# Reworked staging and splitting of the pair-kernel weights, with earlier field splits and a later bank copy

A Trainium2 kernel in raw Bass, reviewed for correctness before it was run.

## The reference

~~~python
import numpy as np
import jax
import jax.numpy as jnp
def _softmax(x, axis=-1):
    return jax.nn.softmax(x, axis=axis)
def _gelu(x):
    return jax.nn.gelu(x, approximate=True)
def _silu(x):
    return jax.nn.silu(x)
def _sigmoid(x):
    return jax.nn.sigmoid(x)
def _layernorm(x, axis=-1, eps=1e-05):
    m = jnp.mean(x, axis=axis, keepdims=True)
    v = jnp.var(x, axis=axis, keepdims=True)
    return (x - m) / jnp.sqrt(v + eps)
def _scatter_add(tgt, idx, src, axis=0):
    return tgt.at[idx].add(src)
def _segment_sum(src, seg, n):
    return jax.ops.segment_sum(src, seg, n)
kernel_name = 'mk_dlrm_tower_d1_rec_r8_ef8a60'
def setup_inputs(seed: int=0):
    np.random.seed(seed)
    _w = jnp.asarray
    def _rec_inputs():
        import jax
        import jax.numpy as jnp
        _tk = jax.random.key(seed)
        dense_ctx = jax.random.normal(jax.random.fold_in(_tk, 190), (2048, 16), jnp.float32)
        ids = jnp.stack([jax.random.randint(jax.random.fold_in(_tk, 200 + f), (2048,), 0, v, jnp.int32) for f, v in enumerate([125000, 12500, 12500, 1250, 1250, 125000, 12500, 12500, 1000, 125000, 12500, 12500, 1000, 1000, 1250, 12500, 1000, 12500, 1250, 1000, 1000, 1250, 1000, 1250, 1000, 1250, 1000, 1000, 1000, 1250, 1250, 1000])], axis=1)
        tbl_0 = 0.05 * jax.random.normal(jax.random.fold_in(_tk, 500 + 0), (125000, 64), jnp.float32)
        tbl_1 = 0.05 * jax.random.normal(jax.random.fold_in(_tk, 500 + 1), (12500, 64), jnp.float32)
        tbl_2 = 0.05 * jax.random.normal(jax.random.fold_in(_tk, 500 + 2), (12500, 64), jnp.float32)
        tbl_3 = 0.05 * jax.random.normal(jax.random.fold_in(_tk, 500 + 3), (1250, 64), jnp.float32)
        tbl_4 = 0.05 * jax.random.normal(jax.random.fold_in(_tk, 500 + 4), (1250, 64), jnp.float32)
        tbl_5 = 0.05 * jax.random.normal(jax.random.fold_in(_tk, 500 + 5), (125000, 64), jnp.float32)
        tbl_6 = 0.05 * jax.random.normal(jax.random.fold_in(_tk, 500 + 6), (12500, 64), jnp.float32)
        tbl_7 = 0.05 * jax.random.normal(jax.random.fold_in(_tk, 500 + 7), (12500, 64), jnp.float32)
        tbl_8 = 0.05 * jax.random.normal(jax.random.fold_in(_tk, 500 + 8), (1000, 64), jnp.float32)
        tbl_9 = 0.05 * jax.random.normal(jax.random.fold_in(_tk, 500 + 9), (125000, 64), jnp.float32)
        tbl_10 = 0.05 * jax.random.normal(jax.random.fold_in(_tk, 500 + 10), (12500, 64), jnp.float32)
        tbl_11 = 0.05 * jax.random.normal(jax.random.fold_in(_tk, 500 + 11), (12500, 64), jnp.float32)
        tbl_12 = 0.05 * jax.random.normal(jax.random.fold_in(_tk, 500 + 12), (1000, 64), jnp.float32)
        tbl_13 = 0.05 * jax.random.normal(jax.random.fold_in(_tk, 500 + 13), (1000, 64), jnp.float32)
        tbl_14 = 0.05 * jax.random.normal(jax.random.fold_in(_tk, 500 + 14), (1250, 64), jnp.float32)
        tbl_15 = 0.05 * jax.random.normal(jax.random.fold_in(_tk, 500 + 15), (12500, 64), jnp.float32)
        tbl_16 = 0.05 * jax.random.normal(jax.random.fold_in(_tk, 500 + 16), (1000, 64), jnp.float32)
        tbl_17 = 0.05 * jax.random.normal(jax.random.fold_in(_tk, 500 + 17), (12500, 64), jnp.float32)
        tbl_18 = 0.05 * jax.random.normal(jax.random.fold_in(_tk, 500 + 18), (1250, 64), jnp.float32)
        tbl_19 = 0.05 * jax.random.normal(jax.random.fold_in(_tk, 500 + 19), (1000, 64), jnp.float32)
        tbl_20 = 0.05 * jax.random.normal(jax.random.fold_in(_tk, 500 + 20), (1000, 64), jnp.float32)
        tbl_21 = 0.05 * jax.random.normal(jax.random.fold_in(_tk, 500 + 21), (1250, 64), jnp.float32)
        tbl_22 = 0.05 * jax.random.normal(jax.random.fold_in(_tk, 500 + 22), (1000, 64), jnp.float32)
        tbl_23 = 0.05 * jax.random.normal(jax.random.fold_in(_tk, 500 + 23), (1250, 64), jnp.float32)
        tbl_24 = 0.05 * jax.random.normal(jax.random.fold_in(_tk, 500 + 24), (1000, 64), jnp.float32)
        tbl_25 = 0.05 * jax.random.normal(jax.random.fold_in(_tk, 500 + 25), (1250, 64), jnp.float32)
        tbl_26 = 0.05 * jax.random.normal(jax.random.fold_in(_tk, 500 + 26), (1000, 64), jnp.float32)
        tbl_27 = 0.05 * jax.random.normal(jax.random.fold_in(_tk, 500 + 27), (1000, 64), jnp.float32)
        tbl_28 = 0.05 * jax.random.normal(jax.random.fold_in(_tk, 500 + 28), (1000, 64), jnp.float32)
        tbl_29 = 0.05 * jax.random.normal(jax.random.fold_in(_tk, 500 + 29), (1250, 64), jnp.float32)
        tbl_30 = 0.05 * jax.random.normal(jax.random.fold_in(_tk, 500 + 30), (1250, 64), jnp.float32)
        tbl_31 = 0.05 * jax.random.normal(jax.random.fold_in(_tk, 500 + 31), (1000, 64), jnp.float32)
        _rk = jax.random.fold_in(_tk, 7)
        W_top1 = 0.0441942 * jax.random.normal(jax.random.fold_in(_tk, 801), (512, 512), jnp.float32)
        W_top2 = 0.0441942 * jax.random.normal(jax.random.fold_in(_tk, 802), (512, 256), jnp.float32)
        W_top3 = 0.0625 * jax.random.normal(jax.random.fold_in(_tk, 803), (256, 1), jnp.float32)
        b_top1 = jnp.zeros((512,), jnp.float32)
        b_top2 = jnp.zeros((256,), jnp.float32)
        return (dense_ctx, ids, tbl_0, tbl_1, tbl_2, tbl_3, tbl_4, tbl_5, tbl_6, tbl_7, tbl_8, tbl_9, tbl_10, tbl_11, tbl_12, tbl_13, tbl_14, tbl_15, tbl_16, tbl_17, tbl_18, tbl_19, tbl_20, tbl_21, tbl_22, tbl_23, tbl_24, tbl_25, tbl_26, tbl_27, tbl_28, tbl_29, tbl_30, tbl_31, W_top1, b_top1, W_top2, b_top2, W_top3)
    dense_ctx, ids, tbl_0, tbl_1, tbl_2, tbl_3, tbl_4, tbl_5, tbl_6, tbl_7, tbl_8, tbl_9, tbl_10, tbl_11, tbl_12, tbl_13, tbl_14, tbl_15, tbl_16, tbl_17, tbl_18, tbl_19, tbl_20, tbl_21, tbl_22, tbl_23, tbl_24, tbl_25, tbl_26, tbl_27, tbl_28, tbl_29, tbl_30, tbl_31, W_top1, b_top1, W_top2, b_top2, W_top3 = _rec_inputs()
    def _L0_rec_setup():
        import jax, jax.numpy as jnp
        import numpy as np
        B, F, E = (512, 32, 64)
        P = F * (F - 1) // 2
        key = jax.random.key(seed)
        k1, k2 = jax.random.split(key)
        x = jax.random.normal(k1, (B, F, E), dtype=jnp.float32)
        kernel = jax.random.normal(k2, (E, P, E), dtype=jnp.float32) * 0.05
        return {'x': x, 'kernel': kernel}
    _L0_rec_all = _L0_rec_setup()
    _L0_rec_in = {k: v for k, v in _L0_rec_all.items() if k in ('kernel',)}
    del _L0_rec_all
    return {'dense_ctx': dense_ctx, 'ids': ids, 'tbl_0': tbl_0, 'tbl_1': tbl_1, 'tbl_2': tbl_2, 'tbl_3': tbl_3, 'tbl_4': tbl_4, 'tbl_5': tbl_5, 'tbl_6': tbl_6, 'tbl_7': tbl_7, 'tbl_8': tbl_8, 'tbl_9': tbl_9, 'tbl_10': tbl_10, 'tbl_11': tbl_11, 'tbl_12': tbl_12, 'tbl_13': tbl_13, 'tbl_14': tbl_14, 'tbl_15': tbl_15, 'tbl_16': tbl_16, 'tbl_17': tbl_17, 'tbl_18': tbl_18, 'tbl_19': tbl_19, 'tbl_20': tbl_20, 'tbl_21': tbl_21, 'tbl_22': tbl_22, 'tbl_23': tbl_23, 'tbl_24': tbl_24, 'tbl_25': tbl_25, 'tbl_26': tbl_26, 'tbl_27': tbl_27, 'tbl_28': tbl_28, 'tbl_29': tbl_29, 'tbl_30': tbl_30, 'tbl_31': tbl_31, 'W_top1': W_top1, 'b_top1': b_top1, 'W_top2': W_top2, 'b_top2': b_top2, 'W_top3': W_top3, 'L0_rec_kernel': _L0_rec_in['kernel']}
def reference(dense_ctx, ids, tbl_0, tbl_1, tbl_2, tbl_3, tbl_4, tbl_5, tbl_6, tbl_7, tbl_8, tbl_9, tbl_10, tbl_11, tbl_12, tbl_13, tbl_14, tbl_15, tbl_16, tbl_17, tbl_18, tbl_19, tbl_20, tbl_21, tbl_22, tbl_23, tbl_24, tbl_25, tbl_26, tbl_27, tbl_28, tbl_29, tbl_30, tbl_31, W_top1, b_top1, W_top2, b_top2, W_top3, L0_rec_kernel):
    import jax
    import jax.numpy as jnp
    def _L0_rec_ref(x, kernel):
        import jax, jax.numpy as jnp
        import numpy as np
        B, F, E = (512, 32, 64)
        P = F * (F - 1) // 2
        nf = x.shape[1]
        row_idx, col_idx = np.triu_indices(nf, k=1)
        p = x[:, row_idx, :]
        q = x[:, col_idx, :]
        kp = jnp.einsum('bpe,fpe,bpf->bp', p, kernel, q)
        return kp
    e = jnp.stack([tbl_0[ids[:, 0]], tbl_1[ids[:, 1]], tbl_2[ids[:, 2]], tbl_3[ids[:, 3]], tbl_4[ids[:, 4]], tbl_5[ids[:, 5]], tbl_6[ids[:, 6]], tbl_7[ids[:, 7]], tbl_8[ids[:, 8]], tbl_9[ids[:, 9]], tbl_10[ids[:, 10]], tbl_11[ids[:, 11]], tbl_12[ids[:, 12]], tbl_13[ids[:, 13]], tbl_14[ids[:, 14]], tbl_15[ids[:, 15]], tbl_16[ids[:, 16]], tbl_17[ids[:, 17]], tbl_18[ids[:, 18]], tbl_19[ids[:, 19]], tbl_20[ids[:, 20]], tbl_21[ids[:, 21]], tbl_22[ids[:, 22]], tbl_23[ids[:, 23]], tbl_24[ids[:, 24]], tbl_25[ids[:, 25]], tbl_26[ids[:, 26]], tbl_27[ids[:, 27]], tbl_28[ids[:, 28]], tbl_29[ids[:, 29]], tbl_30[ids[:, 30]], tbl_31[ids[:, 31]]], axis=1)
    z = _L0_rec_ref(e, L0_rec_kernel)
    z = z.reshape(z.shape[0], -1)
    h = jnp.concatenate([z, dense_ctx], axis=1)
    h = jnp.maximum(h @ W_top1 + b_top1, 0.0)
    h = jnp.maximum(h @ W_top2 + b_top2, 0.0)
    y = h @ W_top3
    return y
_drawn_inputs = setup_inputs
def setup_inputs(seed=0):
    import zlib
    import numpy as np
    out = dict(_drawn_inputs(seed))
    spreads = {'b_top1': (0.0, 0.1), 'b_top2': (0.0, 0.1)}
    factors = {'tbl_0': 6.413,
     'tbl_1': 5.931,
     'tbl_2': 5.79,
     'tbl_3': 5.841,
     'tbl_4': 4.74,
     'tbl_5': 6.029,
     'tbl_6': 5.631,
     'tbl_7': 5.011,
     'tbl_8': 5.646,
     'tbl_9': 5.807,
     'tbl_10': 5.564,
     'tbl_11': 5.427,
     'tbl_12': 5.258,
     'tbl_13': 5.173,
     'tbl_14': 5.735,
     'tbl_15': 5.652,
     'tbl_16': 5.334,
     'tbl_17': 5.952,
     'tbl_18': 5.013,
     'tbl_19': 5.405,
     'tbl_20': 5.226,
     'tbl_21': 5.622,
     'tbl_22': 5.976,
     'tbl_23': 5.897,
     'tbl_24': 5.938,
     'tbl_25': 5.478,
     'tbl_26': 5.614,
     'tbl_27': 5.534,
     'tbl_28': 5.855,
     'tbl_29': 5.589,
     'tbl_30': 5.66,
     'tbl_31': 6.04}
    for name, (base, spread) in spreads.items():
        noise = np.random.default_rng([zlib.crc32(name.encode()), seed]).standard_normal(out[name].shape)
        drawn = base * np.exp(spread * noise) if base else spread * noise
        out[name] = jnp.asarray(drawn.astype(out[name].dtype))
    for name, factor in factors.items():
        out[name] = (out[name] * factor).astype(out[name].dtype)
    return out
~~~

## The kernel before

This version passed the check below.

~~~python
from contextlib import ExitStack
import concourse.bass as bass
from concourse import mybir
F32 = mybir.dt.float32
F32R = mybir.dt.float32r
I32 = mybir.dt.int32
ALU = mybir.AluOpType
ACT = mybir.ActivationFunctionType
B, F, E = 2048, 32, 64
DENSE, H1, H2 = 16, 512, 256
P = 128
N = 512
CHUNKS = B // N
TILES = N // P
LEFT = F // 4
X_SLOTS = F // 2 - 1
L_SLOT = X_SLOTS
def group_list():
    groups = []
    for j in range(2, F):
        if j % 4 == 3:
            groups.append(("left", j, j // 4))
        groups += [("pair", j, k) for k in range(j // 2)]
    return groups
def slot_of(group):
    kind, _, k = group
    return k if kind == "pair" else L_SLOT
def field_pairs(group):
    kind, j, k = group
    if kind == "pair":
        return (2 * k, j), (2 * k + 1, j)
    return (4 * k, 4 * k + 1), (4 * k + 2, 4 * k + 3)
def moving_fields(group):
    kind, j, k = group
    return (j,) if kind == "pair" else (4 * k + 1, 4 * k + 3)
GROUPS = group_list()
DUOS = len(GROUPS) // 2
QUADS = len(GROUPS) // 4
DUO = [sorted(GROUPS[2 * d:2 * d + 2], key=slot_of) for d in range(DUOS)]
REGULAR = [g for g in GROUPS if g[0] == "pair"]
Z_QUADS = P // 8
Z_BANKS = -(-QUADS // Z_QUADS)
SUM_ROWS = 2 * (QUADS - (Z_BANKS - 1) * Z_QUADS)
LEFT_COLS = LEFT * 3 * E
PIECE = 1024
PIECES = len(GROUPS) * 2 * E // PIECE
PIECES_AHEAD = 8
HIGH_SLOT = X_SLOTS - 2 * PIECE // N
FIRST_BORROWED_FIELD = 2 * HIGH_SLOT
ROWS_RING = 8
HALF_RING = 4
def kernel_piece(group):
    return 0 if group[0] == "left" else 1 + REGULAR.index(group) * 2 * E // PIECE
def duos_where(test):
    return [d for d in range(DUOS) if any(test(g) for g in DUO[d])]
FIRST_DUO = {j: duos_where(lambda g: j in (g[1],))[0] for j in range(2, F)}
LAST_MOVING = {j: duos_where(lambda g: j in moving_fields(g))[-1] for j in range(1, F)}
LAST_READ = {s: duos_where(lambda g: g[0] == "pair" and slot_of(g) == s)[-1] for s in range(X_SLOTS)}
LEFT_DUO = {m: duos_where(lambda g: g[0] == "left" and g[2] == m)[0] for m in range(LEFT)}
PIECES_BY = {j: min(PIECES, -(-PIECES * (j + 1) // (FIRST_BORROWED_FIELD - 2))) for j in range(F)}
NEXT_TURN = {FIRST_DUO[F - 2]: 0, FIRST_DUO[F - 1]: 1, FIRST_DUO[F - 1] + 4: 2, FIRST_DUO[F - 1] + 6: 3}
NEXT_SPLIT = {FIRST_DUO[F - 1] // 2 * 2 + 6: 1}
def split_before():
    at = {}
    for j in range(4, F):
        early, late = FIRST_DUO[j - 2] + 2, FIRST_DUO[j]
        at[j] = early + early % 2 if early + early % 2 <= late else min(early, late)
    return at
SPLIT_BEFORE = split_before()
COPY_BEFORE = {kb: DUO[2 * (Z_QUADS * (kb + 1) + 1)][-1][1] + 3 for kb in range(Z_BANKS - 1)}
def z_rows():
    rows, dense = [], 0
    for kb in range(Z_BANKS):
        for r in range(P):
            column_tile, s, half = r // 32, r % 32 // 2, r % 2
            quad = kb * Z_QUADS + s
            if quad < QUADS:
                group = DUO[2 * quad + column_tile // 2][column_tile % 2]
                rows.append(field_pairs(group)[half])
            else:
                rows.append(dense)
                dense += 1
    return rows
def dlrm_tower(nc, ids, tables, pair_kernel, dense, w1, b1, w2, b2, w3, z_dram, out):
    with ExitStack() as ctx:
        def psum(name, shape):
            return ctx.enter_context(nc.psum_tensor(name, shape, F32))
        def sem(name):
            return ctx.enter_context(nc.semaphore(name))
        place = [-(-nc.sbuf_base // 32) * 32]
        def sb(name, shape, dt, at=place):
            width = 4
            for s in shape[1:]:
                width *= s
            t = nc.alloc_sbuf_tensor_at(name, shape, dt, offset=at[0])
            at[0] += -(-width // 32) * 32
            return t
        kernel_at = place[0]
        k_left = sb("k_left", [P, LEFT, 3, E], F32R)
        freed = [place[0]]
        k_reg = sb("k_reg", [P, len(REGULAR), 2 * E], F32R)
        loaded_left = nc.alloc_sbuf_tensor_at("loaded_left", [P, LEFT, 3, E], F32, offset=kernel_at)
        loaded_reg = [nc.alloc_sbuf_tensor_at(f"loaded_reg{i}", [P, 8, 2 * E], F32, offset=freed[0] + i * 4 * PIECE)
                      for i in range(PIECES - 1)]
        multiplier = sb("multiplier", [P, X_SLOTS + 1, N], F32)
        rows = sb("rows", [P, ROWS_RING, TILES, E], F32)
        doubled = sb("doubled", [P, TILES, 2, E], F32)
        halves = sb("halves", [P, HALF_RING, 2, N], F32R)
        products = sb("products", [P, 4, 2, N], F32)
        sums = sb("sums", [P, N], F32)
        idx = sb("idx", [P, TILES, F], I32)
        identity = sb("identity", [P, P], F32)
        selector = sb("selector", [P, 62], F32)
        w1_sb = sb("w1_sb", [P, 4, H1], F32, freed)
        w2_sb = sb("w2_sb", [P, 4, H2], F32, freed)
        w3_sb = sb("w3_sb", [P, 2], F32, freed)
        b1_sb = sb("b1_sb", [P, 4], F32, freed)
        b2_sb = sb("b2_sb", [P, 2], F32, freed)
        z_sb = sb("z_sb", [P, CHUNKS, Z_BANKS, N], F32, freed)
        h1_sb = sb("h1_sb", [P, 2, 4, N], F32, freed)
        h2_sb = sb("h2_sb", [P, 2, 2, N], F32, freed)
        y_sb = sb("y_sb", [1, B], F32, freed)
        freed_groups = -(-(freed[0] - kernel_at - 4 * LEFT_COLS) // (4 * 2 * E))
        freed_duo = FIRST_DUO[REGULAR[freed_groups][1] + 1]
        y_ps = [psum(f"y_ps{i}", [P, 2, N]) for i in range(2)]
        sum_ps = [psum(f"sum_ps{i}", [P, N]) for i in range(2)]
        turned = [psum(f"turned{i}", [P, N]) for i in range(2)]
        ids_landed = sem("ids_landed")
        rows_landed = [sem(f"rows_landed{i}") for i in range(ROWS_RING)]
        rows_doubled = sem("rows_doubled")
        pool_passed = sem("pool_passed")
        identity_cleared = sem("identity_cleared")
        identity_made = sem("identity_made")
        selector_cleared = sem("selector_cleared")
        selector_made = sem("selector_made")
        zeros_made = sem("zeros_made")
        kernel_landed = [sem(f"kernel_landed{i}") for i in range(PIECES_AHEAD)]
        kernel_high = sem("kernel_high")
        kernel_split = sem("kernel_split")
        field_turned = sem("field_turned")
        field_stored = sem("field_stored")
        field_split = sem("field_split")
        duo_ready = sem("duo_ready")
        duo_multiplied = sem("duo_multiplied")
        quad_summed = sem("quad_summed")
        bank_copied = sem("bank_copied")
        bank_spilled = sem("bank_spilled")
        dense_placed = sem("dense_placed")
        weights_landed = sem("weights_landed")
        z_landed = [sem(f"z_landed{c}") for c in range(CHUNKS)]
        h1_ready = sem("h1_ready")
        h1_kept = sem("h1_kept")
        h2_ready = sem("h2_ready")
        h2_kept = sem("h2_kept")
        y_ready = sem("y_ready")
        y_kept = sem("y_kept")
        out_written = sem("out_written")
        SPILLED = (Z_BANKS - 1 + 4) * 16
        def loaded(p, lo, hi):
            if p == 0:
                return loaded_left[lo:hi, :, 0:3:2, :]
            return loaded_reg[p - 1][lo:hi].rearrange("p g (b e) -> p g b e", e=E)
        def kept(p, lo, hi):
            if p == 0:
                return k_left[lo:hi, :, 0:3:2, :]
            return k_reg[lo:hi, (p - 1) * 8:p * 8, :].rearrange("p g (b e) -> p g b e", e=E)
        def high_beside(p):
            at = HIGH_SLOT + p % 2 * 2
            return multiplier[E:P, at:at + 2, :].rearrange("p s n -> p (s n)").rearrange("p (g b e) -> p g b e", b=2, e=E)
        block = ctx.enter_context(nc.Block())
        @block.gpsimd
        def _(pool):
            nc.gpsimd.memset(identity[:], 0.0).then_inc(identity_cleared, 1)
            pool.wait_ge(identity_cleared, 1)
            nc.gpsimd.affine_select(out=identity[:], in_=identity[:], compare_op=ALU.not_equal, fill=1.0, base=0,
                                    pattern=[[-1, P]], channel_multiplier=1).then_inc(identity_made, 1)
            def gather(c, first):
                if not first:
                    for s in range(ROWS_RING):
                        pool.wait_ge(rows_landed[s], c * (F // ROWS_RING) * TILES * 16)
                        pool.sem_inc(pool_passed, 1)
                src = ids[:, 0] if first else ids[:, bass.ds(c, 1)].rearrange("p o t f -> p (o t) f")
                pool.dma_start(idx[:], src).then_inc(ids_landed, 16)
                pool.wait_ge(ids_landed, c * 16 + 16)
                pool.sem_inc(pool_passed, 1)
                for j in range(F):
                    if not first or j >= ROWS_RING:
                        pool.wait_ge(rows_doubled, c * F + (j - ROWS_RING + 1))
                        pool.sem_inc(pool_passed, 1)
                    for t in range(TILES):
                        pool.indirect_dma_start(rows[:, j % ROWS_RING, t, :], None, tables[j],
                                                bass.IndirectOffsetOnAxis(ap=idx[:, t, j:j + 1], axis=0)
                                                ).then_inc(rows_landed[j % ROWS_RING], 16)
            gather(0, True)
            with pool.Fori(1, CHUNKS) as c:
                gather(c, False)
        @block.sync
        def _(sp):
            for p in range(PIECES):
                if p >= PIECES_AHEAD:
                    sp.wait_ge(kernel_split, p - PIECES_AHEAD + 1)
                for half in range(2):
                    dst = loaded(p, half * E, half * E + E)
                    src = pair_kernel[p].rearrange("f (g b e) -> f g b e", b=2, e=E)
                    if p == 0:
                        for b in range(2):
                            sp.dma_start(dst[:, :, b], src[:, :, b]).then_inc(kernel_landed[0], 16)
                    else:
                        sp.dma_start(dst, src).then_inc(kernel_landed[p % PIECES_AHEAD], 16)
            for q in range(4):
                sp.dma_start(z_dram[Z_BANKS - 1, q * 32 + SUM_ROWS:q * 32 + 32, :],
                             dense[q * 4:q * 4 + 4, :]).then_inc(dense_placed, 16)
            def spill(c, kb):
                sp.wait_ge(bank_copied, c * Z_BANKS + kb + 1)
                if kb < Z_BANKS - 1:
                    sp.dma_start(z_dram[kb, :, bass.ds(c * N, N)], sums[:]).then_inc(bank_spilled, 16)
                else:
                    for q in range(4):
                        sp.dma_start(z_dram[kb, q * 32:q * 32 + SUM_ROWS, bass.ds(c * N, N)],
                                     sums[q * 32:q * 32 + SUM_ROWS, :]).then_inc(bank_spilled, 16)
            for kb in range(Z_BANKS - 1):
                spill(0, kb)
            with sp.Fori(1, CHUNKS) as c:
                spill(c - 1, Z_BANKS - 1)
                for kb in range(Z_BANKS - 1):
                    spill(c, kb)
            sp.wait_ge(duo_ready, (CHUNKS - 1) * DUOS + freed_duo)
            for dst, src in ((w1_sb, w1), (w2_sb, w2), (w3_sb, w3), (b1_sb, b1), (b2_sb, b2)):
                sp.dma_start(dst[:], src).then_inc(weights_landed, 16)
            sp.wait_ge(dense_placed, 4 * 16)
            for c in range(CHUNKS):
                if c == CHUNKS - 1:
                    spill(c, Z_BANKS - 1)
                sp.wait_ge(bank_spilled, (c + 1) * SPILLED)
                sp.dma_start(z_sb[:, c], z_dram[:, :, c * N:c * N + N].rearrange("k p n -> p k n")).then_inc(z_landed[c], 16)
            sp.wait_ge(y_kept, CHUNKS)
            sp.dma_start(out, y_sb[:]).then_inc(out_written, 16)
            sp.wait_ge(out_written, 16)
        @block.tensor
        def _(pe):
            def turn(c, j, first):
                pe.wait_ge(rows_doubled, c * F + j + 1)
                if j == 2:
                    pe.wait_ge(field_stored, c * F + 1)
                elif j > 2:
                    pe.wait_ge(field_split, c * (F - 1) + j - 2)
                elif not first:
                    pe.wait_ge(field_split, c * (F - 1) + j - 1)
                for t in range(TILES):
                    last = nc.tensor.transpose(turned[j % 2][:, t * P:(t + 1) * P],
                                               doubled[:, t].rearrange("p d e -> p (d e)"),
                                               identity[:])
                last.then_inc(field_turned, 1)
            def bilinear(c, d, first):
                if not first or d >= 2:
                    pe.wait_ge(duo_multiplied, c * DUOS + d - 1)
                for bank, group in enumerate(DUO[d]):
                    kind, j, k = group
                    if kind == "pair":
                        r = REGULAR.index(group)
                        parts = [(k_reg[:, r, :], j)]
                    else:
                        blocks = k_left[:, k].rearrange("p b e -> p (b e)")
                        parts = [(blocks[:, 0:2 * E], 4 * k + 1), (blocks[:, E:3 * E], 4 * k + 3)]
                    for n, (stationary, field) in enumerate(parts):
                        for half in range(2):
                            last = nc.tensor.matmul(y_ps[d % 2][:, bank, :], stationary,
                                                    halves[:, field % HALF_RING, half, :],
                                                    start=(n == 0 and half == 0),
                                                    stop=(n == len(parts) - 1 and half == 1))
                last.then_inc(duo_ready, 1)
            def add_up(c, quad, first):
                pe.wait_ge(duo_multiplied, c * DUOS + 2 * quad + 2)
                kb, s = quad // Z_QUADS, quad % Z_QUADS
                if s == 0 and not (first and kb < 2):
                    pe.wait_ge(bank_copied, c * Z_BANKS + kb - 1)
                for q in range(4):
                    last = nc.tensor.matmul(sum_ps[kb % 2][32 * q:32 * q + 32, :], selector[:, 30 - 2 * s:62 - 2 * s],
                                            products[:, (2 * quad + q // 2) % 4, q % 2, :],
                                            start=(s == 0), stop=(s == Z_QUADS - 1 or quad == QUADS - 1))
                last.then_inc(quad_summed, 1)
            def chunk(c, first):
                if first:
                    pe.wait_ge(identity_made, 1)
                    turn(c, 0, first)
                    turn(c, 1, first)
                    turn(c, 2, first)
                    turn(c, 3, first)
                    pe.wait_ge(zeros_made, 1)
                    pe.wait_ge(selector_made, 2)
                else:
                    add_up(c - 1, QUADS - 1, False)
                pieces = 0
                for d in range(DUOS):
                    if d in NEXT_TURN and first:
                        turn(c + 1, NEXT_TURN[d], False)
                    elif d in NEXT_TURN:
                        with pe.If(c < CHUNKS - 1):
                            turn(c + 1, NEXT_TURN[d], False)
                    for j in range(2, F):
                        if FIRST_DUO[j] == d:
                            if j + 2 < F:
                                turn(c, j + 2, first)
                            pe.wait_ge(field_split, c * (F - 1) + j)
                    if first and max(map(kernel_piece, DUO[d])) + 1 > pieces:
                        pieces = max(map(kernel_piece, DUO[d])) + 1
                        pe.wait_ge(kernel_split, pieces)
                    bilinear(c, d, first)
                    if d % 2 and d > 2:
                        add_up(c, d // 2 - 1, first)
            chunk(0, True)
            with pe.Fori(1, CHUNKS) as c:
                chunk(c, False)
            add_up(CHUNKS - 1, QUADS - 1, False)
            def layer1(c):
                pe.wait_ge(z_landed[c], 16)
                for n in range(4):
                    if c:
                        pe.wait_ge(h1_kept, (c - 1) * 4 + n + 1)
                    else:
                        pe.wait_ge(duo_multiplied, CHUNKS * DUOS)
                    for kb in range(4):
                        last = nc.tensor.matmul(y_ps[n // 2][:, n % 2, :], w1_sb[:, kb, n * P:n * P + P],
                                                z_sb[:, c, kb, :], start=(kb == 0), stop=(kb == 3))
                    last.then_inc(h1_ready, 1)
            def layer2(c):
                pe.wait_ge(h1_kept, 4 * c + 4)
                for n in range(2):
                    if c:
                        pe.wait_ge(h2_kept, (c - 1) * 2 + n + 1)
                    else:
                        pe.wait_ge(bank_copied, CHUNKS * Z_BANKS)
                    for kb in range(4):
                        last = nc.tensor.matmul(sum_ps[n][:], w2_sb[:, kb, n * P:n * P + P], h1_sb[:, c % 2, kb, :],
                                                start=(kb == 0), stop=(kb == 3))
                    last.then_inc(h2_ready, 1)
            def layer3(c):
                pe.wait_ge(h2_kept, 2 * c + 2)
                if c >= 2:
                    pe.wait_ge(y_kept, c - 1)
                for kb in range(2):
                    last = nc.tensor.matmul(turned[c % 2][0:1, :], w3_sb[:, kb:kb + 1], h2_sb[:, c % 2, kb, :],
                                            start=(kb == 0), stop=(kb == 1))
                last.then_inc(y_ready, 1)
            pe.wait_ge(weights_landed, 5 * 16)
            for step in range(CHUNKS + 2):
                if step < CHUNKS:
                    layer1(step)
                if 1 <= step <= CHUNKS:
                    layer2(step - 1)
                if step >= 2:
                    layer3(step - 2)
        @block.scalar
        def _(act):
            def kernel_piece_high(p):
                loads = 2 * (p // PIECES_AHEAD + 1) + (2 if p % PIECES_AHEAD == 0 else 0)
                act.wait_ge(kernel_landed[p % PIECES_AHEAD], loads * 16)
                nc.scalar.activation(kept(p, 0, E), loaded(p, 0, E), ACT.Copy)
                if p >= 2:
                    act.wait_ge(kernel_split, p - 1)
                nc.scalar.activation(high_beside(p).bitcast(F32R), loaded(p, E, P),
                                     ACT.Copy).then_inc(kernel_high, 1)
            def double(c, j):
                act.wait_ge(rows_landed[j % ROWS_RING], (c * (F // ROWS_RING) + j // ROWS_RING + 1) * TILES * 16)
                if not isinstance(c, int) or j:
                    act.wait_ge(field_turned, c * F + j)
                nc.scalar.activation(doubled[:], rows[:, j % ROWS_RING].unsqueeze(2).broadcast_to([P, TILES, 2, E]),
                                     ACT.Copy).then_inc(rows_doubled, 1)
            def store(c, j, first):
                act.wait_ge(field_turned, c * F + j + 1)
                bank = turned[j % 2]
                ops = []
                if j:
                    if j > HALF_RING:
                        act.wait_ge(duo_ready, c * DUOS + LAST_MOVING[j - HALF_RING] + 1)
                    elif not first:
                        before = j + F - HALF_RING if j < HALF_RING else F - HALF_RING
                        act.wait_ge(duo_ready, (c - 1) * DUOS + LAST_MOVING[before] + 1)
                    last = nc.scalar.activation(halves[:, j % HALF_RING, 0, :], bank[:], ACT.Copy)
                if j < 2 * X_SLOTS:
                    if not first:
                        act.wait_ge(duo_multiplied, (c - 1) * DUOS + LAST_READ[j // 2] + 1)
                    elif j == FIRST_BORROWED_FIELD:
                        act.wait_ge(kernel_split, PIECES)
                    at = j % 2 * E
                    last = nc.scalar.activation(multiplier[at:at + E, j // 2, :], bank[at:at + E, :], ACT.Copy)
                if j % 4 == 2:
                    m = j // 4
                    if m:
                        act.wait_ge(duo_multiplied, c * DUOS + LEFT_DUO[m - 1] + 1)
                    elif not first:
                        act.wait_ge(duo_multiplied, (c - 1) * DUOS + LEFT_DUO[LEFT - 1] + 1)
                    act.wait_ge(field_stored, c * F + j - 1)
                    nc.scalar.activation(multiplier[0:E, L_SLOT, :], multiplier[0:E, j // 2 - 1, :], ACT.Copy)
                    last = nc.scalar.activation(multiplier[E:P, L_SLOT, :], bank[E:P, :], ACT.Copy)
                last.then_inc(field_stored, 1)
            def copy_bank(c, kb, first):
                act.wait_ge(quad_summed, c * QUADS + min(Z_QUADS * (kb + 1), QUADS))
                if not first or kb:
                    act.wait_ge(bank_spilled, c * SPILLED + kb * 16)
                nc.scalar.activation(sums[:], sum_ps[kb % 2][:], ACT.Copy).then_inc(bank_copied, 1)
            def chunk(c, first):
                double(c, 0)
                for j in range(F):
                    if first:
                        for p in range(PIECES_BY[j - 1] if j else 0, PIECES_BY[j]):
                            kernel_piece_high(p)
                    for kb in range(Z_BANKS - 1):
                        if COPY_BEFORE[kb] == j:
                            copy_bank(c, kb, first)
                    if not first and j + 1 < F:
                        double(c, j + 1)
                    store(c, j, first)
                    if first and j + 1 < F:
                        double(c, j + 1)
                    if j == 2 and not first:
                        copy_bank(c - 1, Z_BANKS - 1, False)
                for kb in range(Z_BANKS - 1):
                    if COPY_BEFORE[kb] >= F:
                        copy_bank(c, kb, first)
            chunk(0, True)
            with act.Fori(1, CHUNKS) as c:
                chunk(c, False)
            copy_bank(CHUNKS - 1, Z_BANKS - 1, False)
            def keep1(c):
                if c >= 2:
                    act.wait_ge(h2_ready, 2 * (c - 1))
                for n in range(4):
                    act.wait_ge(h1_ready, 4 * c + n + 1)
                    nc.scalar.activation(h1_sb[:, c % 2, n, :], y_ps[n // 2][:, n % 2, :], ACT.Relu,
                                         bias=b1_sb[:, n:n + 1]).then_inc(h1_kept, 1)
            def keep2(c):
                if c >= 2:
                    act.wait_ge(y_ready, c - 1)
                for n in range(2):
                    act.wait_ge(h2_ready, 2 * c + n + 1)
                    nc.scalar.activation(h2_sb[:, c % 2, n, :], sum_ps[n][:], ACT.Relu,
                                         bias=b2_sb[:, n:n + 1]).then_inc(h2_kept, 1)
            act.wait_ge(weights_landed, 5 * 16)
            for step in range(CHUNKS + 1):
                if step < CHUNKS:
                    keep1(step)
                if step >= 1:
                    keep2(step - 1)
        @block.vector
        def _(dve):
            nc.vector.memset(k_left[:, :, 1, :].bitcast(F32), 0.0).then_inc(zeros_made, 1)
            nc.vector.memset(selector[:], 0.0).then_inc(selector_cleared, 1)
            dve.wait_ge(selector_cleared, 1)
            nc.vector.memset(selector[0:E, 30:31], 1.0).then_inc(selector_made, 1)
            nc.vector.memset(selector[E:P, 31:32], 1.0).then_inc(selector_made, 1)
            def kernel_piece_low(p):
                dve.wait_ge(kernel_high, p + 1)
                nc.vector.tensor_tensor(kept(p, E, P), loaded(p, E, P),
                                        high_beside(p), ALU.subtract).then_inc(kernel_split, 1)
            def split(c, j):
                dve.wait_ge(field_stored, c * F + j + 1)
                nc.vector.tensor_tensor(halves[:, j % HALF_RING, 1, :], turned[j % 2][:],
                                        halves[:, j % HALF_RING, 0, :].bitcast(F32), ALU.subtract).then_inc(field_split, 1)
            def multiply(c, d, first):
                if not first or d >= 4:
                    dve.wait_ge(quad_summed, c * QUADS + d // 2 - 1)
                dve.wait_ge(duo_ready, c * DUOS + d + 1)
                s0, s1 = (slot_of(g) for g in DUO[d])
                if s0 == s1:
                    for bank in range(2):
                        last = nc.vector.tensor_tensor(products[:, d % 4, bank, :], y_ps[d % 2][:, bank, :],
                                                       multiplier[:, s0, :], ALU.mult)
                else:
                    last = nc.vector.tensor_tensor(products[:, d % 4], y_ps[d % 2][:],
                                                   multiplier[:, s0:s1 + 1:s1 - s0, :], ALU.mult)
                last.then_inc(duo_multiplied, 1)
            def chunk(c, first):
                def split_next(j):
                    if first:
                        for p in range(PIECES_BY[j - 1] if j > 1 else 0, PIECES_BY[j]):
                            kernel_piece_low(p)
                    split(c, j)
                for j in range(1 if first else 2, 4):
                    split_next(j)
                for d in range(DUOS):
                    if d in NEXT_SPLIT and first:
                        split(c + 1, NEXT_SPLIT[d])
                    elif d in NEXT_SPLIT:
                        with dve.If(c < CHUNKS - 1):
                            split(c + 1, NEXT_SPLIT[d])
                    for j in range(4, F):
                        if SPLIT_BEFORE[j] == d:
                            split_next(j)
                    for j in range(2, F):
                        if FIRST_DUO[j] == d:
                            dve.wait_ge(field_stored, c * F + j)
                    multiply(c, d, first)
            chunk(0, True)
            with dve.Fori(1, CHUNKS) as c:
                chunk(c, False)
            for c in range(CHUNKS):
                dve.wait_ge(y_ready, c + 1)
                nc.vector.tensor_copy(y_sb[:, c * N:c * N + N], turned[c % 2][0:1, :]).then_inc(y_kept, 1)
def kernel(**inputs):
    import numpy as np
    import concourse.bacc as bacc
    from concourse.bass_utils import run_bass_kernel_spmd
    pair_number = {}
    for i in range(F):
        for j in range(i + 1, F):
            pair_number[i, j] = len(pair_number)
    ids = np.ascontiguousarray(np.asarray(inputs["ids"]).reshape(CHUNKS, TILES, P, F).transpose(2, 0, 1, 3))
    order = [pair_number[p] for g in sorted(GROUPS, key=lambda g: g[0] != "left") for p in field_pairs(g)]
    k = np.asarray(inputs["L0_rec_kernel"])[:, order, :].reshape(E, PIECES, PIECE)
    pair_kernel = np.ascontiguousarray(k.transpose(1, 0, 2))
    pairs = len(pair_number)
    w1_rows = [pair_number[r] if isinstance(r, tuple) else pairs + r for r in z_rows()]
    w1 = np.ascontiguousarray(np.asarray(inputs["W_top1"])[w1_rows].reshape(4, P, H1).transpose(1, 0, 2))
    w2 = np.ascontiguousarray(np.asarray(inputs["W_top2"]).reshape(4, P, H2).transpose(1, 0, 2))
    w3 = np.ascontiguousarray(np.asarray(inputs["W_top3"]).reshape(2, P).T)
    b1 = np.ascontiguousarray(np.asarray(inputs["b_top1"]).reshape(4, P).T)
    b2 = np.ascontiguousarray(np.asarray(inputs["b_top2"]).reshape(2, P).T)
    dense = np.ascontiguousarray(np.asarray(inputs["dense_ctx"]).T)
    arrays = {"ids": ids, "pair_kernel": pair_kernel, "dense": dense, "w1": w1, "b1": b1, "w2": w2, "b2": b2, "w3": w3}
    for f in range(F):
        arrays[f"tbl_{f}"] = np.ascontiguousarray(inputs[f"tbl_{f}"])
    nc = bacc.Bacc("TRN2", target_bir_lowering=False, num_devices=1)
    ap = {n: nc.dram_tensor(n + "_dram", a.shape, mybir.dt.from_np(a.dtype), kind="ExternalInput").ap()
          for n, a in arrays.items()}
    z_dram = nc.dram_tensor("z_dram", (Z_BANKS, P, B), F32, kind="Internal").ap()
    out = nc.dram_tensor("out_dram", (1, B), F32, kind="ExternalOutput").ap()
    dlrm_tower(nc, ap["ids"], [ap[f"tbl_{f}"] for f in range(F)], ap["pair_kernel"], ap["dense"], ap["w1"], ap["b1"],
               ap["w2"], ap["b2"], ap["w3"], z_dram, out)
    r = run_bass_kernel_spmd(nc, [{n + "_dram": a for n, a in arrays.items()}], core_ids=[0])
    return r.results[0]["out_dram"].reshape(B, 1)
~~~

## The change

The 31 kernel pieces are no longer loaded onto their final place and split there. They land in four staging buffers at the tail of `k_reg`, and the last four land in borrowed multiplier slots. One 128-partition activation then rounds a piece into place, and one in-place subtraction turns the upper half into the low part. This drops the second activation and the separate buffer for the high part. The fields below 10 are split one or two duos earlier where there is room, and the last bank of a chunk is copied at field 8 of the next chunk instead of field 2, so that ACT and DVE stall less at the start of a chunk.

~~~diff
--- before.py
+++ after.py
@@ -43,13 +43,18 @@
 SUM_ROWS = 2 * (QUADS - (Z_BANKS - 1) * Z_QUADS)
 LEFT_COLS = LEFT * 3 * E
 PIECE = 1024
 PIECES = len(GROUPS) * 2 * E // PIECE
-PIECES_AHEAD = 8
-HIGH_SLOT = X_SLOTS - 2 * PIECE // N
-FIRST_BORROWED_FIELD = 2 * HIGH_SLOT
+STAGES, LATE_STAGES = 4, 2
+EARLY = PIECES - STAGES
+BORROWED_SLOT = X_SLOTS - LATE_STAGES * PIECE // N
+FIRST_BORROWED_FIELD = 2 * BORROWED_SLOT
 ROWS_RING = 8
 HALF_RING = 4
+def stage_of(p):
+    if p < EARLY:
+        return p % STAGES, p // STAGES + 1
+    return STAGES + (p - EARLY) % LATE_STAGES, (p - EARLY) // LATE_STAGES + 1
 def kernel_piece(group):
     return 0 if group[0] == "left" else 1 + REGULAR.index(group) * 2 * E // PIECE
 def duos_where(test):
     return [d for d in range(DUOS) if any(test(g) for g in DUO[d])]
@@ -63,9 +68,9 @@
 def split_before():
     at = {}
     for j in range(4, F):
         early, late = FIRST_DUO[j - 2] + 2, FIRST_DUO[j]
-        at[j] = early + early % 2 if early + early % 2 <= late else min(early, late)
+        at[j] = min(early - 1, late) if j < 10 else early + early % 2 if early + early % 2 <= late else min(early, late)
     return at
 SPLIT_BEFORE = split_before()
 COPY_BEFORE = {kb: DUO[2 * (Z_QUADS * (kb + 1) + 1)][-1][1] + 3 for kb in range(Z_BANKS - 1)}
 def z_rows():
@@ -98,11 +103,10 @@
         kernel_at = place[0]
         k_left = sb("k_left", [P, LEFT, 3, E], F32R)
         freed = [place[0]]
         k_reg = sb("k_reg", [P, len(REGULAR), 2 * E], F32R)
-        loaded_left = nc.alloc_sbuf_tensor_at("loaded_left", [P, LEFT, 3, E], F32, offset=kernel_at)
-        loaded_reg = [nc.alloc_sbuf_tensor_at(f"loaded_reg{i}", [P, 8, 2 * E], F32, offset=freed[0] + i * 4 * PIECE)
-                      for i in range(PIECES - 1)]
+        staged = [nc.alloc_sbuf_tensor_at(f"staged{i}", [P, PIECE], F32,
+                                          offset=freed[0] + (EARLY - 1 + i) * 4 * PIECE) for i in range(STAGES)]
         multiplier = sb("multiplier", [P, X_SLOTS + 1, N], F32)
         rows = sb("rows", [P, ROWS_RING, TILES, E], F32)
         doubled = sb("doubled", [P, TILES, 2, E], F32)
         halves = sb("halves", [P, HALF_RING, 2, N], F32R)
@@ -133,9 +137,9 @@
         identity_made = sem("identity_made")
         selector_cleared = sem("selector_cleared")
         selector_made = sem("selector_made")
         zeros_made = sem("zeros_made")
-        kernel_landed = [sem(f"kernel_landed{i}") for i in range(PIECES_AHEAD)]
+        kernel_landed = [sem(f"kernel_landed{i}") for i in range(STAGES + LATE_STAGES)]
         kernel_high = sem("kernel_high")
         kernel_split = sem("kernel_split")
         field_turned = sem("field_turned")
         field_stored = sem("field_stored")
@@ -156,18 +160,17 @@
         y_kept = sem("y_kept")
         out_written = sem("out_written")
         SPILLED = (Z_BANKS - 1 + 4) * 16
         def loaded(p, lo, hi):
-            if p == 0:
-                return loaded_left[lo:hi, :, 0:3:2, :]
-            return loaded_reg[p - 1][lo:hi].rearrange("p g (b e) -> p g b e", e=E)
+            stage = stage_of(p)[0]
+            if stage < STAGES:
+                return staged[stage][lo:hi, :]
+            at = BORROWED_SLOT + (stage - STAGES) * PIECE // N
+            return multiplier[lo:hi, at:at + PIECE // N, :].rearrange("p s n -> p (s n)")
         def kept(p, lo, hi):
             if p == 0:
                 return k_left[lo:hi, :, 0:3:2, :]
             return k_reg[lo:hi, (p - 1) * 8:p * 8, :].rearrange("p g (b e) -> p g b e", e=E)
-        def high_beside(p):
-            at = HIGH_SLOT + p % 2 * 2
-            return multiplier[E:P, at:at + 2, :].rearrange("p s n -> p (s n)").rearrange("p (g b e) -> p g b e", b=2, e=E)
         block = ctx.enter_context(nc.Block())
         @block.gpsimd
         def _(pool):
             nc.gpsimd.memset(identity[:], 0.0).then_inc(identity_cleared, 1)
@@ -196,18 +199,13 @@
                 gather(c, False)
         @block.sync
         def _(sp):
             for p in range(PIECES):
-                if p >= PIECES_AHEAD:
-                    sp.wait_ge(kernel_split, p - PIECES_AHEAD + 1)
+                stage, uses = stage_of(p)
+                if uses > 1:
+                    sp.wait_ge(kernel_split, p + 1 - (STAGES if p < EARLY else LATE_STAGES))
                 for half in range(2):
-                    dst = loaded(p, half * E, half * E + E)
-                    src = pair_kernel[p].rearrange("f (g b e) -> f g b e", b=2, e=E)
-                    if p == 0:
-                        for b in range(2):
-                            sp.dma_start(dst[:, :, b], src[:, :, b]).then_inc(kernel_landed[0], 16)
-                    else:
-                        sp.dma_start(dst, src).then_inc(kernel_landed[p % PIECES_AHEAD], 16)
+                    sp.dma_start(loaded(p, half * E, half * E + E), pair_kernel[p]).then_inc(kernel_landed[stage], 16)
             for q in range(4):
                 sp.dma_start(z_dram[Z_BANKS - 1, q * 32 + SUM_ROWS:q * 32 + 32, :],
                              dense[q * 4:q * 4 + 4, :]).then_inc(dense_placed, 16)
             def spill(c, kb):
@@ -351,16 +349,16 @@
                 if step >= 2:
                     layer3(step - 2)
         @block.scalar
         def _(act):
+            def as_groups(ap):
+                return ap.rearrange("p (g b e) -> p g b e", b=2, e=E)
             def kernel_piece_high(p):
-                loads = 2 * (p // PIECES_AHEAD + 1) + (2 if p % PIECES_AHEAD == 0 else 0)
-                act.wait_ge(kernel_landed[p % PIECES_AHEAD], loads * 16)
-                nc.scalar.activation(kept(p, 0, E), loaded(p, 0, E), ACT.Copy)
-                if p >= 2:
-                    act.wait_ge(kernel_split, p - 1)
-                nc.scalar.activation(high_beside(p).bitcast(F32R), loaded(p, E, P),
-                                     ACT.Copy).then_inc(kernel_high, 1)
+                stage, uses = stage_of(p)
+                act.wait_ge(kernel_landed[stage], uses * 32)
+                if p >= EARLY:
+                    act.wait_ge(kernel_split, EARLY)
+                nc.scalar.activation(kept(p, 0, P), as_groups(loaded(p, 0, P)), ACT.Copy).then_inc(kernel_high, 1)
             def double(c, j):
                 act.wait_ge(rows_landed[j % ROWS_RING], (c * (F // ROWS_RING) + j // ROWS_RING + 1) * TILES * 16)
                 if not isinstance(c, int) or j:
                     act.wait_ge(field_turned, c * F + j)
@@ -412,9 +410,9 @@
                         double(c, j + 1)
                     store(c, j, first)
                     if first and j + 1 < F:
                         double(c, j + 1)
-                    if j == 2 and not first:
+                    if j == 8 and not first:
                         copy_bank(c - 1, Z_BANKS - 1, False)
                 for kb in range(Z_BANKS - 1):
                     if COPY_BEFORE[kb] >= F:
                         copy_bank(c, kb, first)
@@ -450,10 +448,10 @@
             nc.vector.memset(selector[0:E, 30:31], 1.0).then_inc(selector_made, 1)
             nc.vector.memset(selector[E:P, 31:32], 1.0).then_inc(selector_made, 1)
             def kernel_piece_low(p):
                 dve.wait_ge(kernel_high, p + 1)
-                nc.vector.tensor_tensor(kept(p, E, P), loaded(p, E, P),
-                                        high_beside(p), ALU.subtract).then_inc(kernel_split, 1)
+                nc.vector.tensor_tensor(kept(p, E, P), loaded(p, E, P).rearrange("p (g b e) -> p g b e", b=2, e=E),
+                                        kept(p, E, P).bitcast(F32), ALU.subtract).then_inc(kernel_split, 1)
             def split(c, j):
                 dve.wait_ge(field_stored, c * F + j + 1)
                 nc.vector.tensor_tensor(halves[:, j % HALF_RING, 1, :], turned[j % 2][:],
                                         halves[:, j % HALF_RING, 0, :].bitcast(F32), ALU.subtract).then_inc(field_split, 1)
~~~

## The check

The check is the build for the chip, then a run in the instruction-level simulator with its race detector on. The run must end, and the outputs must be finite and agree with the reference within bounds. The ways it can end:

A. it passes
B. a data race: two accesses to the same memory (SBUF, PSUM or DRAM) that nothing orders, a PSUM bank conflict among them
C. a semaphore race: a wait that different increments can meet, or an increment or clear that is not ordered with a wait and can change what the wait sees
D. deadlock or hang: instructions wait on each other for ever, whether the build finds the cycle, the simulator stops, or the run times out
E. NaN or inf turns up in an output or on the way
F. wrong values: finite, but they differ from the reference by more than the check allows
G. a read of memory that was never written or still holds another tile's data, or an access out of bounds
H. the build refuses the kernel: no space, an operand or instruction that the hardware rules do not allow, or a check of the builder such as low-precision accumulation
I. the chip stops the program with an error

## The review, before the run

**Staging addresses (the largest risk).** There are 248 groups, so `PIECES` = 31 and `EARLY` = 27. `staged[i]` starts at the base of `k_reg` plus (26+i)·4096 bytes. `kept(p)` starts at (p-1)·4096.
- Pieces 1..26 keep to blocks 0..25, clear of staging. Piece 0 goes to `k_left`.
- Pieces 27..30 are kept exactly on `staged[0..3]`, whose last users are pieces 24, 25, 26 and 23.
- `act.wait_ge(kernel_split, EARLY)` holds ACT until DVE has finished pieces 0..26. This closes the overwrite.

**Stage reuse by DMA.**
- An early piece waits for `kernel_split >= p-3`, which covers piece p-4, the previous user.
- Piece 29 waits for 28 and piece 30 for 29, which cover pieces 27 and 28.
- DVE increments only after waiting on `kernel_high`, so ACT's read is ordered as well.
- Pieces 27 and 28 need no wait. Slots 11..14 are untouched until `store(0, 22)`, which waits for `kernel_split >= PIECES`. `L_SLOT` is 15, outside the borrowed range. The strided multiplier reads name only two slots, as before.

**Landing counts.** Each use adds two DMAs of 16, and ACT waits for `uses * 32`. The next load on that semaphore is issued only after that piece's split, so no later increment can meet the wait. Six semaphores cover stages 0..5.

**High and low parts.** ACT writes all 128 partitions as F32R. DVE then writes partitions 64..127 as `loaded - kept`, with the output exactly over in1.
- Both inputs start at partition 64, so there is no quadrant mismatch.
- fp32 `tensor_tensor` has no two-port mode (the Trainium skill, "VectorE: DVE Perf Modes"), so the exact overlap is an ordinary elementwise update.
- PE waits on `kernel_split`, which follows `kernel_high`. The values equal the old ones.

**Deadlock in kernel loading.** `PIECES_BY` runs 2, 4, 5, 7, 8, 10, 11, 13, … and reaches 31 at j=19.
- ACT's piece p at field j needs DVE's piece p-4, which lies in `split_next(j-2)` or earlier.
- The tightest case is piece 27 at j=17, which needs piece 26 in `split_next(16)`. That sits at duo 24. The duos before it use fields up to 14, and PE's `turn(16)` needs `double(16)`, issued at the end of ACT's j=15. No cycle.
- Piece 30 at j=19 needs piece 28 in `split_next(18)`. Safe.

**Earlier splits.** `FIRST_DUO` for j=2..10 is 0, 0, 1, 2, 3, 5, 7, 9, 11. The new places for j=4..9 are 1, 1, 2, 3, 4, 6, in ascending order.
- Split 5 before multiply 1: `turn(5)` is at duo 0, and store 5 needs `duo_ready` 1.
- Split 6 before multiply 2: store 6 needs `duo_multiplied` 1.
- Split 7 before multiply 3: store 7 needs `duo_ready` 2.
- Split 8 before multiply 4: `turn(8)` is at duo 3, and store 8 needs `duo_ready` 3.
- Split 9 before multiply 6: `LAST_MOVING[5]` is 5 because of the left group, so store 9 needs bilinear 5. That needs four multiplies, and DVE has done six.
- The same holds in loop chunks, where `double` precedes `store`. Reuse of `halves` stays ordered through store's `duo_ready` wait and `field_stored`.

**Bank copy moved to j == 8.** It waits for `quad_summed` 62c, which `add_up(c-1, QUADS-1)` supplies at the start of PE's chunk.
- Quad 0 needs only `bank_copied` 4c-1. Quad 16 needs 4c, but is added at duo 35, long after ACT's field 8.
- The next copy is at j=20, so the order of `bank_copied` and `bank_spilled` holds.
- Stores 3..8 no longer sit behind that wait. Each has its own `duo_ready`, `duo_multiplied` or `field_turned` guard, so nothing relied on it.
- PE writes `sum_ps[0]` while ACT reads `sum_ps[1]`, which are different banks.

**Shapes, space and leftovers.** DMA shapes are [64, 1024] on both sides, and the rearranged views are [128, 8, 2, 64] on ACT and [64, 8, 2, 64] on DVE. The final weight and activation buffers end at 77,920 bytes into `k_reg`, below staging at 106,496. No removed name is still used. Every staged byte is written before it is read.

Least trust: the handover of the staging blocks to pieces 27..30, since a single wait carries all of it; the numbers close.

A 91%, B 3%, C 1%, D 2%, E 0.5%, F 1%, G 0.5%, H 1%, I 0%.
Forecast: A.

## The result

The version passed the check.

## Why

The pass fits a trace in which each new reuse of memory has a wait and no wait looks forward. No run leaves out a single part, so every effect of a slip below is reasoned, not run.

**Staging under its final owner.** `staged[i]` lies at `(EARLY - 1 + i) * 4 * PIECE` past the base of `k_reg`, that is at blocks 26 to 29. `kept(p)` for p = 27..30 is exactly those four blocks, and `kept` for p = 1..26 ends below them. The last early users of the staging buffers are pieces 24, 25, 26 and 23. `act.wait_ge(kernel_split, EARLY)` makes ACT wait for 27 splits, pieces 0 to 26, before it writes there. Without it, piece 27 at field 17 would have little to lean on. ACT has then passed `store` of field 16, which waits for field 16's turn, placed before duo 22 on PE, and so for only 20 multiplies, while DVE splits piece 24 after 22 multiplies. ACT's write and DVE's read would be unordered (not run).

**Staging refilled by DMA.** `sp.wait_ge(kernel_split, p + 1 - (STAGES if p < EARLY else LATE_STAGES))` asks for piece p-4, or p-2 for the late pieces. DVE adds to `kernel_split` only after `dve.wait_ge(kernel_high, p + 1)`, so ACT's read of the old bytes is covered too. With `STAGES` in both branches, piece 29 would wait for 26 splits and could land on piece 27 unsplit (not run).

**Landing counts.** A stage gets two increments of 16 per use, and ACT waits for `uses * 32`. `stage_of` gives late pieces their own stages 4 and 5 and counts them from 1, so no early landing can satisfy them.

**Borrowed slots.** Pieces 27 to 30 land in multiplier slots 11 to 14. The first store there is field 22, behind `act.wait_ge(kernel_split, PIECES)`. The quota `PIECES_BY` reaches 31 at field 19, so ACT has issued every piece before that wait.

**In-place split.** ACT rounds all 128 partitions, then DVE writes the upper half over its own second input with the same access pattern. PE's wait on `kernel_split` follows both. The operands equal the old ones in value, only their places moved.

**Earlier field splits.** Fields 4 to 9 now split before duos 1, 1, 2, 3, 4 and 6. Field 9 waits for the most duos. Its store waits for 6, because the left group in duo 5 still moves field 5. Duo 5 needs four multiplies, and DVE has issued six. Put before multiply 3, it would stall, since duo 5 would never get its fourth multiply (not run).

**Later bank copy.** Bank 3 sits in `sum_ps[1]`. The next writer of that bank is quad 16 at duo 35, behind a wait for `bank_copied` 4c. ACT reaches the copy after field 8, whose turn is at duo 3. The next copy comes before field 20, so the order of copies is kept.

The pass does not show which of these waits were tight in time, whether the version is faster, or whether the check would have caught each slip.

## On a chip

The simulator pass leaves open the subtraction on a chip whose output lies exactly over its second input. The page "VectorE: DVE Perf Modes" gives fp32 `tensor_tensor` no two-port mode, which removes the overlap hazard described there, but nothing shown measures this in-place form on a chip. How a chip rounds the F32R copy, and so the accuracy of the split, also rests on nothing shown.

## The review in hindsight

The forecast was right. The deciding step was to lay the staging blocks over the final blocks by number, find pieces 24, 25, 26 and 23 as their last users, and see that `act.wait_ge(kernel_split, EARLY)` covers all of them. The trace of field 9, with `LAST_MOVING[5]` being 5 because of the left group, closed the split that waits for the most duos.

One sentence is too broad: "ACT's piece p at field j needs DVE's piece p-4, which lies in `split_next(j-2)` or earlier." Piece 4 at field 2 needs piece 0, and that sits in `split_next(1)`, one field back. It does no harm, because the kernel part of `split_next(1)`, which comes before its field split, needs only pieces 0 to 3, which ACT issues by field 1. Pieces 27 and 30, which depend on one field back as well, were traced by hand in the review; piece 29 at field 18, which needs piece 27 from `split_next(17)`, was not.

## What to carry to other kernels

When a staging buffer shares memory with the final place of later pieces, number the blocks, list the last user of each, and check that one wait covers the highest of them before the first overwrite. When the reuse distance changes partway, as here from four pieces to two, check the wait formula and the landing count in each range. When a split or copy moves earlier or later in program order, recount what its wait needs against what the waiting engine has already issued.
